# A change to a kernel

A Trainium2 kernel in Tile for eight cores. Each change is traced through the code before it is run; then its result is given, and at the end why.

## The inputs

From the reference program:

~~~python
kernel_name = 'mk_flamingo_gated_d1_seqx_r4_d19e44'
~~~

The reference program's inputs, by name, type and shape, before any split over the cores:

~~~text
x: bfloat16 [4, 512, 256]
ctx_768: bfloat16 [4, 1024, 192]
g_xattn: bfloat16 [1]
g_ffn: bfloat16 [1]
L0_xattn_Wq: bfloat16 [256, 256]
L0_xattn_bq: bfloat16 [256]
L0_xattn_Wk: bfloat16 [192, 256]
L0_xattn_bk: bfloat16 [256]
L0_xattn_Wv: bfloat16 [192, 256]
L0_xattn_bv: bfloat16 [256]
L0_xattn_Wo: bfloat16 [256, 256]
L0_xattn_bo: bfloat16 [256]
L0_ffn_norm_weight: bfloat16 [256]
L0_ffn_router_w: bfloat16 [8, 256]
L0_ffn_sw1: bfloat16 [256, 1024]
L0_ffn_sb1: bfloat16 [1024]
L0_ffn_sw2: bfloat16 [1024, 256]
L0_ffn_sb2: bfloat16 [256]
L0_ffn_ew1: bfloat16 [8, 256, 1024]
L0_ffn_eb1: bfloat16 [8, 1024]
L0_ffn_ew2: bfloat16 [8, 1024, 256]
L0_ffn_eb2: bfloat16 [8, 256]
~~~

## The kernel

This version passes the check below.

~~~python
import itertools
import concourse.bass as bass
import concourse.tile as tile
from concourse import mybir
from concourse.masks import make_identity
BF = mybir.dt.bfloat16
F32 = mybir.dt.float32
I32 = mybir.dt.int32
U32 = mybir.dt.uint32
ACT = mybir.ActivationFunctionType
ALU = mybir.AluOpType
X = mybir.AxisListType.X
SCORE_LIMIT = 64.0
WHY = "the values are counts of at most 256 selected slots"
def input_shard_spec():
    return {
        "x": (("core_a", "core_b"), "hbm", None),
        "ctx_768": (("core_a", "core_b"), None, None),
    }
def kernel(tc, ins, outs):
    nc = tc.nc
    P = 128
    PE, AC, DV, PL = (mybir.EngineType.PE, mybir.EngineType.Activation, mybir.EngineType.DVE,
                      mybir.EngineType.Pool)
    V, A, G, T = nc.vector, nc.scalar, nc.gpsimd, nc.tensor
    with (
        tc.sbuf_pool(name="const", bufs=1) as cp,
        tc.sbuf_pool(name="wts", bufs=1) as wp,
        tc.sbuf_pool(name="work", bufs=1) as sb,
        tc.sbuf_pool(name="pp", bufs=6) as pp,
        tc.sbuf_pool(name="rot", bufs=3) as rot,
        tc.sbuf_pool(name="sl", bufs=1) as sl,
        tc.psum_pool(name="ps_s", bufs=2) as ps_s,
        tc.psum_pool(name="ps_o", bufs=1) as ps_o,
        tc.psum_pool(name="ps_h", bufs=2) as ps_h,
        tc.psum_pool(name="ps_m", bufs=1) as ps_m,
        tc.block(schedule_with_timeline_sim=True),
    ):
        x_sb = sb.tile([P, 2, 256], BF, name="x_sb")
        nc.sync.dma_start(out=x_sb[:], in_=ins["x"][0].rearrange("(t p) d -> p t d", p=P))
        ctx_sb = sb.tile([P, 8, 192], BF, name="ctx_sb")
        for n in range(2):
            nc.sync.dma_start(out=ctx_sb[:, 4 * n:4 * n + 4, :],
                              in_=ins["ctx_768"][0].rearrange("(p j) d -> p j d", j=8)[:, 4 * n:4 * n + 4, :])
        wk = cp.tile([96, 2, 256], BF, name="wk")
        nc.sync.dma_start(out=wk[:], in_=ins["L0_xattn_Wk"][:].rearrange("(k p) n -> p k n", p=96))
        brow0 = cp.tile([4, P], BF, name="brow0")
        nc.sync.dma_start(out=brow0[0:2, :], in_=ins["L0_xattn_bq"][:].rearrange("(r c) -> r c", c=P))
        nc.sync.dma_start(out=brow0[2:4, :], in_=ins["L0_xattn_bk"][:].rearrange("(r c) -> r c", c=P))
        wq = cp.tile([P, 2, 256], BF, name="wq")
        nc.sync.dma_start(out=wq[:], in_=ins["L0_xattn_Wq"][:].rearrange("(k p) n -> p k n", p=P))
        wv = cp.tile([96, 2, 256], BF, name="wv")
        nc.sync.dma_start(out=wv[:], in_=ins["L0_xattn_Wv"][:].rearrange("(k p) n -> p k n", p=96))
        gb = cp.tile([P, 2], BF, name="gb")
        nc.sync.dma_start(out=gb[:, 0:1], in_=ins["g_xattn"][:].partition_broadcast(P))
        nc.sync.dma_start(out=gb[:, 1:2], in_=ins["g_ffn"][:].partition_broadcast(P))
        brow = cp.tile([P, P], BF, name="brow")
        NB_SB1, NB_EB2, NB_BO, NB_BV, NB_SB2, NB_NW = 64, 72, 88, 90, 92, 94
        wo = cp.tile([P, 2, 280], BF, name="wo")
        rw8 = cp.tile([8, 256], BF, name="rw8")
        eb8 = cp.tile([8, 256], BF, name="eb8")
        nc.sync.dma_start(out=brow[NB_BO:NB_BO + 2, :], in_=ins["L0_xattn_bo"][:].rearrange("(r c) -> r c", c=P))
        nc.sync.dma_start(out=brow[NB_BV:NB_BV + 2, :], in_=ins["L0_xattn_bv"][:].rearrange("(r c) -> r c", c=P))
        nc.sync.dma_start(out=brow[NB_SB2:NB_SB2 + 2, :], in_=ins["L0_ffn_sb2"][:].rearrange("(r c) -> r c", c=P))
        nc.sync.dma_start(out=brow[NB_NW:NB_NW + 2, :],
                          in_=ins["L0_ffn_norm_weight"][:].rearrange("(r c) -> r c", c=P))
        nc.sync.dma_start(out=brow[0:64, :], in_=ins["L0_ffn_eb1"][:].rearrange("e (r c) -> (e r) c", c=P))
        nc.sync.dma_start(out=brow[64:72, :], in_=ins["L0_ffn_sb1"][:].rearrange("(r c) -> r c", c=P))
        nc.sync.dma_start(out=brow[72:88, :], in_=ins["L0_ffn_eb2"][:].rearrange("e (r c) -> (e r) c", c=P))
        nc.sync.dma_start(out=rw8[:], in_=ins["L0_ffn_router_w"][:, :])
        nc.sync.dma_start(out=eb8[:], in_=ins["L0_ffn_eb2"][:, :])
        nc.sync.dma_start(out=wo[:, :, 0:256], in_=ins["L0_xattn_Wo"][:].rearrange("(k p) n -> p k n", p=P))
        w1 = [wp.tile([P, 2, 1024], BF, name=f"w1_{e}") for e in range(9)]
        w2 = [wp.tile([P, 8, 256], BF, name=f"w2_{e}") for e in range(9)]
        nc.sync.dma_start(out=w1[8][:], in_=ins["L0_ffn_sw1"][:].rearrange("(k p) n -> p k n", p=P))
        nc.sync.dma_start(out=w2[8][:], in_=ins["L0_ffn_sw2"][:].rearrange("(k p) n -> p k n", p=P))
        for e in range(8):
            nc.sync.dma_start(out=w1[e][:], in_=ins["L0_ffn_ew1"][e].rearrange("(k p) n -> p k n", p=P))
            nc.sync.dma_start(out=w2[e][:], in_=ins["L0_ffn_ew2"][e].rearrange("(k p) n -> p k n", p=P))
        man0 = tc.manual_schedule(engines={PE, DV, PL})
        man0.__enter__()
        warm = sb.tile([P, 1], F32, name="warm")
        wz = cp.tile([P, 256], BF, name="wz")
        V.memset(wz[:], 0.0)
        V.memset(warm[:], 0.0)
        A.activation(warm[:], warm[:], ACT.Exp)
        V.memset(brow[96:P, :], 0.0)
        zl = cp.tile([P, 280], BF, name="zl")
        V.memset(zl[:], 0.0)
        mhalf = cp.tile([P, 1], F32, name="mhalf")
        G.memset(mhalf[:], -0.5)
        ident = cp.tile([P, P], BF, name="ident")
        make_identity(nc, ident[:])
        hm = cp.tile([P, 8], F32, name="hm")
        G.memset(hm[:], 1.0)
        G.affine_select(out=hm[:], in_=hm[:], compare_op=ALU.is_ge, fill=0.0, base=0,
                        pattern=[[-16, 8]], channel_multiplier=1)
        G.affine_select(out=hm[:], in_=hm[:], compare_op=ALU.is_ge, fill=0.0, base=15,
                        pattern=[[16, 8]], channel_multiplier=-1)
        iota8 = cp.tile([P, 8], F32, name="iota8")
        G.iota(iota8[:], pattern=[[1, 8]], base=0, channel_multiplier=0, allow_small_or_imprecise_dtypes=True)
        va = sb.tile([P, 8, 16, 17], BF, name="va")
        G.memset(va[:, :, :, 16:17], 1.0)
        wu_ps = ps_s.tile([P, 1024], F32, tag="S", name="wu_ps")
        for i in range(12):
            T.matmul(wu_ps[:, 0:256], lhsT=wz[:, 0:P], rhs=wz[:], start=True, stop=True)
        st = sb.tile([P, 2, 6], F32, name="st")
        mv = sb.tile([P, 2, 2], F32, name="mv")
        rstd = sb.tile([P, 2], F32, name="rstd")
        xh = sb.tile([P, 2, 256], BF, name="xh")
        def ln_stats(t):
            V.bn_stats(out=st[:, t, :], in_=x_sb[:, t, :])
            V.bn_aggr(out=mv[:, t, :], in_=st[:, t, :])
            V.tensor_scalar_add(out=rstd[:, t:t + 1], in0=mv[:, t, 1:2], scalar1=1e-5)
            G.tensor_tensor(out=rstd[:, t:t + 1], in0=rstd[:, t:t + 1], in1=mhalf[:], op=ALU.pow)
        def x_hat(t):
            V.tensor_scalar(out=xh[:, t, :], in0=x_sb[:, t, :], scalar1=mv[:, t, 0:1], scalar2=rstd[:, t:t + 1],
                            op0=ALU.subtract, op1=ALU.mult)
        ln_stats(0)
        x_hat(0)
        cT = sb.tile([96, 2, 1024], BF, name="cT")
        def c_tr(n, k):
            c_ps = (ps_h, ps_s)[n].tile([96, 512], BF, tag="hS"[n], name="c_ps")
            for j in range(4):
                T.transpose(c_ps[:, j * P:(j + 1) * P], ctx_sb[:, n * 4 + j, k * 96:(k + 1) * 96], ident[:])
            return c_ps
        def c_out(n, k, c_ps):
            (A.copy, V.tensor_copy)[k](out=cT[:, k, n * 512:(n + 1) * 512], in_=c_ps[:])
        kT = sb.tile([P, 2, 1024], BF, name="kT")
        qT = sb.tile([P, 2, 256], BF, name="qT")
        qz = sb.tile([P, 2, 16, P], BF, name="qz")
        bt = cp.tile([P, 4], F32, name="bt")
        def k_half(m, n, eng):
            k_ps = ps_h.tile([P, 512], F32, tag="h", name="k_ps")
            for k in range(2):
                T.matmul(k_ps[:], lhsT=wk[:, k, m * P:(m + 1) * P], rhs=cT[:, k, n * 512:(n + 1) * 512],
                         start=(k == 0), stop=(k == 1))
            if eng is A:
                A.activation(kT[:, m, n * 512:(n + 1) * 512], k_ps[:], ACT.Identity, bias=bt[:, 2 + m:3 + m])
            else:
                V.tensor_scalar_add(out=kT[:, m, n * 512:(n + 1) * 512], in0=k_ps[:], scalar1=bt[:, 2 + m:3 + m])
        xT = sb.tile([P, 2, 2, P], BF, name="xT")
        def x_tr(t):
            xT_ps = ps_m.tile([P, 2, P], BF, tag="m", name="xT_ps")
            for k in range(2):
                T.transpose(xT_ps[:, k, :], xh[:, t, k * P:(k + 1) * P], ident[:])
            V.tensor_copy(out=xT[:, t, :, :], in_=xT_ps[:])
        def q_proj(t, m):
            q_ps = ps_m.tile([P, P], F32, tag="m", name="q_ps")
            for k in range(2):
                T.matmul(q_ps[:], lhsT=wq[:, k, m * P:(m + 1) * P], rhs=xT[:, t, k, :], start=(k == 0), stop=(k == 1))
            V.tensor_scalar_add(out=qT[:, m, t * P:(t + 1) * P], in0=q_ps[:], scalar1=bt[:, m:m + 1])
        last_mask = [None]
        def q_mask(t, h, eng):
            last_mask[0] = eng.tensor_scalar_mul(out=qz[:, t, h, :], in0=qT[:, h // 8, t * P:(t + 1) * P],
                                  scalar1=hm[:, h % 8:h % 8 + 1])
        first_v = None
        def v_proj(g):
            nonlocal first_v
            pool, tag = ((ps_o, "o"), (ps_m, "m"), (ps_h, "h"), (ps_h, "h"))[g]
            v_ps = pool.tile([P, 2, 256], F32, tag=tag, name="v_ps")
            for j in range(2):
                for k in range(2):
                    T.matmul(v_ps[:, j, :], lhsT=cT[:, k, (g * 2 + j) * P:(g * 2 + j + 1) * P], rhs=wv[:, k, :],
                             start=(k == 0), stop=(k == 1))
            first_v = V.tensor_copy(out=va[:, g * 2:g * 2 + 2, :, 0:16],
                                    in_=v_ps[:].rearrange("p j (h d) -> p j h d", d=16))
        c00 = c_tr(0, 0)
        c_out(0, 0, c00)
        c01 = c_tr(0, 1)
        c_out(0, 1, c01)
        c10 = c_tr(1, 0)
        c_out(1, 0, c10)
        x_tr(0)
        c11 = c_tr(1, 1)
        bt_ps = ps_o.tile([P, 4], BF, tag="o", name="bt_ps")
        T.transpose(bt_ps[:], brow0[:], ident[0:4, 0:4])
        c_out(1, 1, c11)
        V.tensor_copy(out=bt[:], in_=bt_ps[:])
        k_half(0, 0, A)
        q_proj(0, 0)
        q_mask(0, 0, V)
        q_mask(0, 1, V)
        k_half(0, 1, A)
        v_proj(0)
        iota_c = cp.tile([P, 256], BF, name="iota_c")
        G.iota(iota_c[:], pattern=[[1, 256]], base=0, channel_multiplier=0, allow_small_or_imprecise_dtypes=True)
        iota_b = cp.tile([P, P], BF, name="iota_b")
        G.iota(iota_b[:], pattern=[[1, P]], base=1, channel_multiplier=0, allow_small_or_imprecise_dtypes=True)
        tri = cp.tile([P, P], BF, name="tri")
        G.memset(tri[:], 1.0)
        G.affine_select(out=tri[:], in_=tri[:], compare_op=ALU.is_ge, fill=0.0, base=-1,
                        pattern=[[1, P]], channel_multiplier=-1)
        ones = cp.tile([P, P], BF, name="ones")
        last_const = G.memset(ones[:], 1.0)
        o_tiles = {}
        first_exp = []
        last_s = [None]
        def scores(t, h):
            m = h // 8
            s_ps = ps_s.tile([P, 8, P], F32, tag="S", name="s_ps")
            for j in range(8):
                last_s[0] = T.matmul(s_ps[:, j, :], lhsT=kT[:, m, j * P:(j + 1) * P], rhs=qz[:, t, h, :], start=True, stop=True)
            p_sb = pp.tile([P, 8, P], BF, tag="p", name="p_sb")
            first_exp.append(A.activation(p_sb[:], s_ps[:], ACT.Exp, scale=0.25))
            return p_sb
        zeroth = [scores(0, 0), scores(0, 1)]
        s_mark = last_s[0]
        v_proj(1)
        ln_stats(1)
        man0.__exit__(None, None, None)
        q_mask(0, 2, V)
        for h in range(3, 8):
            q_mask(0, h, G)
        def av(t, h, p_sb):
            if h == 0:
                o_tiles[t] = (ps_o, ps_m)[t].tile([P, 280], F32, tag="om"[t], name="o_ps")
                T.matmul(o_tiles[t][:, 0:272], lhsT=zl[:, 0:P], rhs=zl[:, 0:272], start=True, stop=False,
                         skip_group_check=True)
            for j in range(8):
                T.matmul(o_tiles[t][:, h * 17:(h + 1) * 17], lhsT=p_sb[:, j, :], rhs=va[:, j, h, :], start=False,
                         stop=(h == 15 and j == 7), skip_group_check=True)
        at = sb.tile([P, 2, 256], BF, name="at")
        rl = sb.tile([P, 2, 16], F32, name="rl")
        aT = sb.tile([P, 2, 2, P], BF, name="aT")
        def norm_heads(t, half):
            ov = o_tiles[t][:, 0:272].rearrange("p (h d) -> p h d", d=17)[:, half * 8:half * 8 + 8, :]
            V.reciprocal(out=rl[:, t, half * 8:half * 8 + 8], in_=ov[:, :, 16])
            V.tensor_mul(out=at[:, t, half * P:(half + 1) * P].rearrange("p (h d) -> p h d", d=16),
                         in0=ov[:, :, 0:16],
                         in1=rl[:, t, half * 8:half * 8 + 8].unsqueeze(2).to_broadcast([P, 8, 16]))
        def select(t, half):
            V.copy_predicated(out=at[:, t, half * P:(half + 1) * P], mask=slow[:].to_broadcast([P, P]),
                              data=slow_at[:, t, half * P:(half + 1) * P])
        def attention(t, hooks, ps):
            done = 0
            for h in range(16):
                for f in hooks.get(h, ()):
                    f()
                if h + 2 < 16:
                    ps.append(scores(t, h + 2))
                with tc.issue_after(last_s[0].ins):
                    while done < h - (1 if h < 8 else 0):
                        av(t, done, ps[done])
                        done += 1
            av(t, 15, ps[15])
        def rest_q():
            k_half(1, 0, V)
            q_proj(0, 1)
            for h in range(8, 16):
                q_mask(0, h, G)
            yield
            k_half(1, 1, V)
            x_hat(1)
            yield
            x_tr(1)
            yield
            for m in range(2):
                q_proj(1, m)
            for h in range(16):
                q_mask(1, h, G)
        tg = cp.tile([P, 2], F32, name="tg")
        btf = cp.tile([P, 72], F32, name="btf")
        colb = cp.tile([P, 4], BF, name="colb")
        nwb = cp.tile([P, 2, 256], F32, name="nwb")
        rwf = cp.tile([8, 256], F32, name="rwf")
        r3 = cp.tile([8, 3, 256], BF, name="r3")
        rw3 = cp.tile([P, 2, 24], BF, name="rw3")
        woT = cp.tile([P, 2, 256], BF, name="woT")
        wrf = cp.tile([P, 2, 8], F32, name="wrf")
        xb = sb.tile([P, 2, 256], F32, name="xb")
        lb = sb.tile([P, 8], F32, name="lb")
        xrT = sb.tile([P, 2, 256], BF, name="xrT")
        lx = sb.tile([P, 3, 8], F32, name="lx")
        def weight_work():
            with tc.issue_after(first_exp[0].ins):
                A.activation(tg[:], gb[:], ACT.Exp, scale=2.0)
            V.tensor_scalar_add(out=tg[:], in0=tg[:], scalar1=1.0)
            V.reciprocal(out=tg[:], in_=tg[:])
            V.tensor_scalar(out=tg[:], in0=tg[:], scalar1=-2.0, scalar2=1.0, op0=ALU.mult, op1=ALU.add)
            xr_ps = ps_h.tile([P, 2, 2, P], BF, tag="h", name="xr_ps")
            for t in range(2):
                for k in range(2):
                    T.transpose(xr_ps[:, k, t, :], x_sb[:, t, k * P:(k + 1) * P], ident[:])
            V.tensor_copy(out=xrT[:], in_=xr_ps[:].rearrange("p k t c -> p k (t c)"))
            yield
            bc_ps = ps_h.tile([P, P], BF, tag="h", name="bc_ps")
            T.transpose(bc_ps[:], brow[:], ident[:])
            V.tensor_copy(out=btf[:], in_=bc_ps[:, 0:72])
            V.tensor_copy(out=colb[:], in_=bc_ps[:, NB_BO:NB_BO + 4])
            nw_ps = ps_h.tile([P, 4, P], F32, tag="h", name="nw_ps")
            for i, r in enumerate((NB_NW, NB_NW + 1, NB_SB2, NB_SB2 + 1)):
                T.matmul(nw_ps[:, i, :], lhsT=ident[:, r:r + 1].to_broadcast([P, P]), rhs=brow[:], start=True, stop=True)
            V.tensor_copy(out=nwb[:], in_=nw_ps[:].rearrange("p (a b) c -> p a (b c)", a=2))
            yield
            V.tensor_mul(out=rwf[:], in0=rw8[:], in1=nwb[0:8, 0, :])
            for i in range(3):
                V.tensor_copy(out=r3[:, i, :], in_=rwf[:])
                if i < 2:
                    V.tensor_sub(out=rwf[:], in0=rwf[:], in1=r3[:, i, :])
            r3_ps = ps_h.tile([P, 2, 3, 8], BF, tag="h", name="r3_ps")
            for k in range(2):
                for i in range(3):
                    T.transpose(r3_ps[:, k, i, :], r3[:, i, k * P:(k + 1) * P], ident[0:8, 0:8])
            V.tensor_copy(out=rw3[:], in_=r3_ps[:].rearrange("p k i e -> p k (i e)"))
            yield
            lx_ps = ps_h.tile([P, 3, 24], F32, tag="h", name="lx_ps")
            for i in range(3):
                for k in range(2):
                    T.matmul(lx_ps[:, i, :], lhsT=(xrT[:, k, i * P:(i + 1) * P] if i < 2 else ones[:]), rhs=rw3[:, k, :],
                             start=(k == 0), stop=(k == 1))
            V.reduce_sum(out=lx[:], in_=lx_ps[:].rearrange("p a (i e) -> p a e i", i=3), axis=X)
            wT_ps = ps_h.tile([P, 2, 2, P], BF, tag="h", name="wT_ps")
            for o in range(2):
                for k in range(2):
                    T.transpose(wT_ps[:, o, k, :], wo[:, k, o * P:(o + 1) * P], ident[:])
            V.tensor_copy(out=woT[:], in_=wT_ps[:].rearrange("p o k c -> p o (k c)"))
            yield
            wr_ps = ps_h.tile([P, 2, 24], F32, tag="h", name="wr_ps")
            for k in range(2):
                for o in range(2):
                    T.matmul(wr_ps[:, k, :], lhsT=woT[:, o, k * P:(k + 1) * P], rhs=rw3[:, o, :], start=(o == 0),
                             stop=(o == 1))
            V.reduce_sum(out=wrf[:], in_=wr_ps[:].rearrange("p k (i e) -> p k e i", i=3), axis=X)
            for i in range(3):
                V.tensor_copy(out=wo[:, :, 256 + 8 * i:264 + 8 * i], in_=wrf[:])
                if i < 2:
                    V.tensor_sub(out=wrf[:], in0=wrf[:], in1=wo[:, :, 256 + 8 * i:264 + 8 * i])
        def weight_late():
            be_ps = ps_h.tile([P, 280], F32, tag="h", name="be_ps")
            for k in range(2):
                T.matmul(be_ps[:], lhsT=colb[:, 2 + k:3 + k].to_broadcast([P, P]), rhs=wo[:, k, :], start=(k == 0), stop=False,
                         skip_group_check=True)
            for k in range(2):
                T.matmul(be_ps[:, 256:280], lhsT=colb[:, k:k + 1].to_broadcast([P, P]), rhs=rw3[:, k, :], start=False, stop=False,
                         skip_group_check=True)
                T.matmul(be_ps[:, k * P:(k + 1) * P], lhsT=ident[:, NB_BO + k:NB_BO + k + 1].to_broadcast([P, P]),
                         rhs=brow[:], start=False, stop=(k == 1), skip_group_check=True)
            for t in range(2):
                V.scalar_tensor_tensor(out=xb[:, t, :], in0=be_ps[:, 0:256], scalar=tg[:, 0:1], in1=x_sb[:, t, :],
                                       op0=ALU.mult, op1=ALU.add)
            V.reduce_sum(out=lb[:], in_=be_ps[:, 256:280].rearrange("p (i e) -> p e i", i=3), axis=X)
            for t in range(2):
                V.scalar_tensor_tensor(out=lx[:, t, :], in0=lb[:], scalar=tg[:, 0:1], in1=lx[:, t, :],
                                       op0=ALU.mult, op1=ALU.add)
        slow = sb.tile([P, 1], I32, name="slow")
        slow_at = sb.tile([P, 2, 256], BF, name="slow_at")
        slow_v = []
        def guard():
            blk = cp.tile([P, 8, 16], BF, name="blk")
            with tc.issue_after(first_v.ins):
                V.tensor_copy(out=blk[:], in_=hm[:].unsqueeze(2).to_broadcast([P, 8, 16]))
            am = sb.tile([P, 2, 2], F32, name="am")
            V.tensor_reduce(out=am[:, 0, :], in_=kT[:], axis=X, op=ALU.max, apply_absolute_value=True)
            V.tensor_reduce(out=am[:, 1, :], in_=qT[:], axis=X, op=ALU.max, apply_absolute_value=True)
            ab = sb.tile([P, 2], BF, name="ab")
            V.tensor_mul(out=ab[:], in0=am[:, 0, :], in1=am[:, 1, :])
            bd_ps = ps_m.tile([P, 2], F32, tag="m", name="bd_ps")
            T.matmul(bd_ps[:], lhsT=blk[:].rearrange("p a b -> p (a b)"), rhs=ab[:], start=True, stop=True)
            yield
            ok = sb.tile([P, 2], BF, name="ok")
            V.tensor_scalar(out=ok[:], in0=bd_ps[:], scalar1=0.25, scalar2=SCORE_LIMIT, op0=ALU.mult, op1=ALU.is_le)
            ok_ps = ps_m.tile([P, 1], F32, tag="m", name="ok_ps")
            for m in range(2):
                T.matmul(ok_ps[:], lhsT=ones[:], rhs=ok[:, m:m + 1], start=(m == 0), stop=(m == 1))
            V.tensor_scalar(out=slow[:], in0=ok_ps[:], scalar1=255.5, scalar2=None, op0=ALU.is_lt)
            yield
            _, val = nc.values_load_multi_w_load_instructions(
                slow[0:1, 0:1], min_val=0, max_val=1, skip_runtime_bounds_check_because="the value is a comparison's result")
            slow_v.append(val[0])
        rq, ww, gd = rest_q(), weight_work(), guard()
        def step(g):
            def go():
                with tc.issue_after(last_s[0].ins):
                    next(g, None)
            return go
        def v_late(g):
            with tc.issue_after(s_mark.ins):
                v_proj(g)
        attention(0, {0: [lambda: v_late(2)], 1: [lambda: v_late(3)], 2: [step(rq)], 3: [step(rq)], 4: [step(rq)],
                      5: [step(rq), step(ww)], 6: [step(ww)], 7: [step(ww)], 8: [step(gd)], 9: [step(ww)],
                      10: [step(gd)], 11: [step(ww)], 12: [step(gd)]}, zeroth)
        for g in (rq, ww, gd):
            assert next(g, g) is g
        x2 = sb.tile([P, 2, 256], F32, name="x2")
        xc = sb.tile([P, 2, 256], F32, name="xc")
        nb = sb.tile([P, 2, 256], BF, name="nb")
        nT = sb.tile([P, 2, 2, P], BF, name="nT")
        mm = sb.tile([P, 2, 2, 8], BF, name="mm")
        gm = sb.tile([P, 2, 2, 8], BF, name="gm")
        ci = sb.tile([P, 2, 2, 8], I32, name="ci")
        pk = sb.tile([P, 2, 8], F32, name="pk")
        pos = sb.tile([P, 2, 2], F32, name="pos")
        w12 = sb.tile([P, 2, 2], F32, name="w12")
        def sm(shape, dt, name, t):
            return sb.tile(shape, dt, name=f"{name}{t}")
        nb_op = {}
        def post(t, pool, tag, mpool, mtag):
            if t == 0:
                a_ps = pool.tile([P, P], BF, tag=tag, name="a_ps")
                T.transpose(a_ps[:], at[:, t, P:256], ident[:])
                V.tensor_copy(out=aT[:, t, 1, :], in_=a_ps[:])
            else:
                norm_heads(1, 1)
                select(1, 1)
                a_ps = pool.tile([P, 2, P], BF, tag=tag, name="a_ps")
                for k in range(2):
                    T.transpose(a_ps[:, k, :], at[:, t, k * P:(k + 1) * P], ident[:])
                V.tensor_copy(out=aT[:, t, :, :], in_=a_ps[:])
            yield
            y_ps = mpool.tile([P, 280], F32, tag=mtag, name="y_ps")
            for k in range(2):
                T.matmul(y_ps[:], lhsT=aT[:, t, k, :], rhs=wo[:, k, :], start=(k == 0), stop=(k == 1))
            V.scalar_tensor_tensor(out=x2[:, t, :], in0=y_ps[:, 0:256], scalar=tg[:, 0:1], in1=xb[:, t, :],
                                   op0=ALU.mult, op1=ALU.add)
            st2 = sm([P, 6], F32, "st2", t)
            mv2 = sm([P, 2], F32, "mv2", t)
            lg = sm([P, 8], F32, "lg", t)
            V.bn_stats(out=st2[:], in_=x2[:, t, :])
            V.reduce_sum(out=lg[:], in_=y_ps[:, 256:280].rearrange("p (i e) -> p e i", i=3), axis=X)
            V.bn_aggr(out=mv2[:], in_=st2[:])
            V.scalar_tensor_tensor(out=lg[:], in0=lg[:], scalar=tg[:, 0:1], in1=lx[:, t, :], op0=ALU.mult, op1=ALU.add)
            V.scalar_tensor_tensor(out=lg[:], in0=lx[:, 2, :], scalar=mv2[:, 0:1], in1=lg[:], op0=ALU.mult,
                                   op1=ALU.subtract, reverse1=True)
            u2 = sm([P, 1], F32, "u2", t)
            r2 = sm([P, 1], F32, "r2", t)
            V.tensor_scalar(out=u2[:], in0=mv2[:, 1:2], scalar1=1e-5, scalar2=1e-8, op0=ALU.add, op1=ALU.mult)
            mx = sm([P, 8], F32, "mx", t)
            ix = sm([P, 8], U32, "ix", t)
            V.max(out=mx[:], in_=lg[:])
            V.tensor_add(out=u2[:], in0=u2[:], in1=mv2[:, 1:2])
            G.tensor_tensor(out=r2[:], in0=u2[:], in1=mhalf[:], op=ALU.pow)
            V.max_index(out=ix[:], in_max=mx[:], in_values=lg[:])
            i8 = iota8[:].unsqueeze(1).to_broadcast([P, 2, 8])
            ib = ix[:, 0:2].unsqueeze(2).to_broadcast([P, 2, 8])
            V.tensor_tensor(out=mm[:, t, :, :], in0=i8, in1=ib, op=ALU.is_equal)
            V.tensor_tensor(out=gm[:, t, :, :], in0=i8, in1=ib, op=ALU.is_gt)
            mk = sm([P, 8], F32, "mk", t)
            mko = V.tensor_add(out=mk[:], in0=mm[:, t, 0, :], in1=mm[:, t, 1, :])
            with tc.issue_after(mko.ins):
                V.scalar_tensor_tensor(out=xc[:, t, :], in0=x2[:, t, :], scalar=mv2[:, 0:1], in1=nwb[:, 0, :],
                                       op0=ALU.subtract, op1=ALU.mult)
            yield
            r_ps = pool.tile([P, 3, 8], F32, tag=tag, name="r_ps")
            for i, (l, r) in enumerate(((ones, mm), (tri, mm), (ones, gm))):
                for k in range(2):
                    T.matmul(r_ps[:, i, :], lhsT=l[:], rhs=r[:, t, k, :], start=(k == 0), stop=(k == 1))
            V.tensor_scalar_max(out=ci[0:1, t, 0, :], in0=r_ps[0:1, 0, :], scalar1=1.0)
            V.scalar_tensor_tensor(out=pk[:, t, :], in0=r_ps[:, 1, :], scalar=1.0, in1=mk[:], op0=ALU.add, op1=ALU.mult)
            V.tensor_copy(out=ci[0:1, t, 1, :], in_=r_ps[0:1, 2, :])
            rk = sm([P, 3, 8], F32, "rk", t)
            V.tensor_copy(out=rk[:], in_=r_ps[:])
            nb_op[t] = V.tensor_scalar_mul(out=nb[:, t, :], in0=xc[:, t, :], scalar1=r2[:])
            yield
            n_ps = pool.tile([P, 2, P], BF, tag=tag, name="n_ps")
            for k in range(2):
                T.transpose(n_ps[:, k, :], nb[:, t, k * P:(k + 1) * P], ident[:])
            if t == 1:
                A.copy(out=nT[:, t, :, :], in_=n_ps[:])
            else:
                V.tensor_copy(out=nT[:, t, :, :], in_=n_ps[:])
            tmp = sm([P, 2, 8], F32, "tmp", t)
            V.tensor_add(out=rk[:, 0, :], in0=rk[:, 1, :], in1=rk[:, 2, :])
            V.tensor_mul(out=tmp[:], in0=mm[:, t, :, :], in1=rk[:, 0, :].unsqueeze(1).to_broadcast([P, 2, 8]))
            V.reduce_sum(out=pos[:, t, :], in_=tmp[:], axis=X)
            w = w12[:, t, :]
            nr = sm([P, 1], F32, "nr", t)
            V.tensor_scalar_mul(out=nr[:], in0=r2[:], scalar1=-1.0)
            A.activation(w, mx[:, 0:2], ACT.Exp, scale=nr[:])
        x2b = sb.tile([P, 2, 256], F32, name="x2b")
        mine = [sb.tile([P, 256], BF, name=f"mine{t}") for t in range(2)]
        every = [sb.tile([P, 8, 256], BF, name=f"every{t}") for t in range(2)]
        Ge = sb.tile([P, 2, 8, P], BF, name="Ge")
        Xe = sb.tile([P, 2, 8, 2, P], BF, name="Xe")
        eoS = [sb.tile([P, 8, 2, P], BF, name=f"eoS{t}") for t in range(2)]
        with tc.issue_after(last_mask[0].ins):
            G.memset(slow_at[:], 0.0)
        for t in range(2):
            with tc.issue_after(last_mask[0].ins):
                G.memset(eoS[t][:], 0.0)
        eoT = [sb.tile([P, 2, 384], BF, name=f"eoT{t}") for t in range(2)]
        GT = sb.tile([P, 2, 2, P], BF, name="GT")
        wdT = sb.tile([8, 2, P], BF, name="wdT")
        eo = sb.tile([P, 2, 2, 256], BF, name="eo")
        hS = sb.tile([P, 2, 8, P], BF, name="hS")
        def shared_l1(t, g, ev):
            h_ps = ps_h.tile([P, 4, P], F32, tag="h", name="h_ps")
            for jj in range(4):
                j = g * 4 + jj
                for k in range(2):
                    T.matmul(h_ps[:, jj, :], lhsT=w1[8][:, k, j * P:(j + 1) * P], rhs=nT[:, t, k, :],
                             start=(k == 0), stop=(k == 1))
            for jj in range(4):
                j = g * 4 + jj
                b = btf[:, NB_SB1 + j:NB_SB1 + j + 1]
                if ev is A:
                    A.activation(hS[:, t, j, :], h_ps[:, jj, :], ACT.Relu, bias=b)
                else:
                    V.tensor_scalar(out=hS[:, t, j, :], in0=h_ps[:, jj, :], scalar1=b, scalar2=0.0, op0=ALU.add,
                                    op1=ALU.max)
        def shared_l2(t):
            y_ps = bank([P, 256], "ysh_ps")
            for j in range(8):
                T.matmul(y_ps[:], lhsT=hS[:, t, j, :], rhs=w2[8][:, j, :], start=(j == 0), stop=(j == 7))
            with tc.issue_after(relu_op[0].ins):
                V.scalar_tensor_tensor(out=x2b[:, t, :], in0=nwb[:, 1, :], scalar=tg[:, 1:2], in1=x2[:, t, :],
                                       op0=ALU.mult, op1=ALU.add)
            V.scalar_tensor_tensor(out=x2b[:, t, :], in0=y_ps[:], scalar=tg[:, 1:2], in1=x2b[:, t, :],
                                   op0=ALU.mult, op1=ALU.add)
        def gather(t, evs, e2s=range(4)):
            for e2 in e2s:
                x_ps = ps_h.tile([P, 2, 2, P], F32, tag="h", name="x_ps")
                for i in range(2):
                    e = 2 * e2 + i
                    V.tensor_scalar(out=Ge[:, t, e, :], in0=iota_b[:], scalar1=pk[:, t, e:e + 1], scalar2=None,
                                    op0=ALU.is_equal)
                    for k in range(2):
                        T.matmul(x_ps[:, i, k, :], lhsT=nb[:, t, k * P:(k + 1) * P], rhs=Ge[:, t, e, :], start=True,
                                 stop=True)
                if evs[e2 % 2] is A:
                    A.copy(out=Xe[:, t, 2 * e2:2 * e2 + 2, :, :], in_=x_ps[:])
                else:
                    V.tensor_copy(out=Xe[:, t, 2 * e2:2 * e2 + 2, :, :], in_=x_ps[:])
        regs = {}
        def load_counts(t):
            _, cnt = nc.values_load_multi_w_load_instructions(
                ci[0:1, t, 0, :], engines=[PE, DV, AC], min_val=1, max_val=P,
                skip_runtime_bounds_check_because=WHY)
            _, offs = nc.values_load_multi_w_load_instructions(
                ci[0:1, t, 1, :], engines=[PL], min_val=0, max_val=256,
                skip_runtime_bounds_check_because=WHY)
            if t == 1:
                _, last = nc.values_load_multi_w_load_instructions(
                    ci[0:1, t, 1, 6:8], engines=[DV], min_val=0, max_val=256,
                    skip_runtime_bounds_check_because=WHY)
                offs = offs[:6] + last
            r = {"off": offs}
            for name, eng, base, step in (("pe_r", T, 0, []), ("pe_b", T, 8, None), ("dv_2", V, 0, [(P, 2)]),
                                          ("dv_4", V, 8, [(P, 4)]), ("ac_4", A, 0, [(P, 4)]) if t == 0 else ("ac_1", A, 0, [])):
                r[name] = [eng.shape_register(16 * t + base + e) for e in range(8)]
                for g in range(2):
                    es = range(4 * g, 4 * g + 4)
                    eng.move_shape([r[name][e] for e in es],
                                   [[(0, cnt[e])] if step is None else [(1, cnt[e])] + step for e in es])
            if t == 1:
                r["ac_4"] = {7: A.shape_register(8)}
                A.move_shape([r["ac_4"][7]], [[(1, cnt[7]), (P, 4)]])
            regs[t] = r
        def bias_dyn(t, out, r, e):
            T.matmul(out.shape_from_register(regs[t]["pe_r"][e]), lhsT=brow[:],
                     rhs=ident[:, r:r + 1].to_broadcast([P, P]).shape_from_register(regs[t]["pe_b"][e]),
                     start=True, stop=False)
        hid = {}
        banks = itertools.cycle(((ps_m, "m"), (ps_o, "o")))
        def bank(shape, name):
            pool, tag = next(banks)
            return pool.tile(shape, F32, tag=tag, name=name)
        relu_op = [None]
        def expert_l1(t, e, ev, col=False):
            r = regs[t]
            n = r["pe_r"][e]
            h = hid[t, e] = rot.tile([P, 8, P], BF, tag=f"hR{t}", name="hR")
            h_ps = ps_s.tile([P, 8, P], F32, tag="S", name="h_ps")
            for j in range(8):
                if j >= 4 or not col:
                    bias_dyn(t, h_ps[:, j, :], e * 8 + j, e)
                for k in range(2):
                    T.matmul(h_ps[:, j, :].shape_from_register(n), lhsT=w1[e][:, k, j * P:(j + 1) * P],
                             rhs=Xe[:, t, e, k, :].shape_from_register(n), start=(j < 4 and col and k == 0), stop=(k == 1))
            if ev is not A:
                relu_op[0] = V.tensor_scalar_max(out=h[:, 4:8, :].shape_from_register(r["dv_4"][e]),
                                    in0=h_ps[:, 4:8, :].shape_from_register(r["dv_4"][e]), scalar1=0.0)
            if not col:
                A.activation(h[:, 0:4, :].shape_from_register(r["ac_4"][e]),
                             h_ps[:, 0:4, :].shape_from_register(r["ac_4"][e]), ACT.Relu)
            for j in range(4 if col else 0):
                A.activation(h[:, j, :].shape_from_register(r["ac_1"][e]),
                             h_ps[:, j, :].shape_from_register(r["ac_1"][e]), ACT.Relu,
                             bias=btf[:, e * 8 + j:e * 8 + j + 1])
            if ev is A:
                A.activation(h[:, 4:8, :].shape_from_register(r["ac_4"][e]),
                             h_ps[:, 4:8, :].shape_from_register(r["ac_4"][e]), ACT.Relu)
        def expert_l2(t, e, copy):
            r = regs[t]
            n = r["pe_r"][e]
            h = hid[t, e]
            eo_ps = bank([P, 2, P], "eo_ps")
            for oh in range(2):
                for j in range(8):
                    T.matmul(eo_ps[:, oh, :].shape_from_register(n), lhsT=w2[e][:, j, oh * P:(oh + 1) * P],
                             rhs=h[:, j, :].shape_from_register(n), start=(j == 0), stop=(j == 7))
            V.tensor_copy(out=eoS[t][:, e, :, :].shape_from_register(r["dv_2"][e]),
                          in_=eo_ps[:].shape_from_register(r["dv_2"][e]))
            copy.tensor_copy(out=eoT[t][:, :, bass.ds(r["off"][e], P)], in_=eoS[t][:, e, :, :])
        sel = {}
        def weights(t):
            g12 = sm([P, 2, 256], BF, "g12", t)
            wd = sm([P, 2, 8], BF, "wd", t)
            w, nr = w12[:, t, :], sm([P, 1], F32, "nrw", t)
            V.tensor_scalar_add(out=w, in0=w, scalar1=1.0)
            V.reciprocal(out=w, in_=w)
            V.scalar_tensor_tensor(out=nr[:], in0=w12[:, t, 0:1], scalar=1e-6, in1=w12[:, t, 1:2], op0=ALU.add,
                                   op1=ALU.add)
            V.reciprocal(out=nr[:], in_=nr[:])
            V.tensor_scalar_mul(out=w, in0=w, scalar1=nr[:])
            V.tensor_mul(out=wd[:], in0=mm[:, t, :, :], in1=w12[:, t, :].unsqueeze(2).to_broadcast([P, 2, 8]))
            for i in range(2):
                V.tensor_scalar(out=g12[:, i, :], in0=iota_c[:], scalar1=pos[:, t, i:i + 1],
                                scalar2=w12[:, t, i:i + 1], op0=ALU.is_equal, op1=ALU.mult)
            sel[t] = (g12, wd)
        def combine_w(t):
            g12, wd = sel[t]
            gt_ps = ps_h.tile([P, 3, P], F32, tag="h", name="gt_ps")
            for i in range(2):
                T.matmul(gt_ps[0:8, 2, :], lhsT=wd[:, i, :], rhs=ident[:], start=(i == 0), stop=(i == 1))
            for c in range(2):
                for i in range(2):
                    T.matmul(gt_ps[:, c, :], lhsT=g12[:, i, c * P:(c + 1) * P], rhs=ident[:], start=(i == 0),
                             stop=(i == 1))
            V.tensor_copy(out=GT[:, t, :, :], in_=gt_ps[:, 0:2, :])
            V.tensor_copy(out=wdT[:, t, :], in_=gt_ps[0:8, 2, :])
        def combine_t(t):
            et_ps = ps_h.tile([P, 2, 256], BF, tag="h", name="et_ps")
            for c in range(2):
                for oh in range(2):
                    T.transpose(et_ps[:, c, oh * P:(oh + 1) * P], eoT[t][:, oh, c * P:(c + 1) * P], ident[:])
            V.tensor_copy(out=eo[:, t, :, :], in_=et_ps[:])
        def combine_y(t):
            y_ps = bank([P, 256], "yr_ps")
            T.matmul(y_ps[:], lhsT=wdT[:, t, :], rhs=eb8[:], start=True, stop=False)
            for c in range(2):
                T.matmul(y_ps[:], lhsT=GT[:, t, c, :], rhs=eo[:, t, c, :], start=False, stop=(c == 1))
            V.scalar_tensor_tensor(out=mine[t][:], in0=y_ps[:], scalar=tg[:, 1:2], in1=x2b[:, t, :],
                                   op0=ALU.mult, op1=ALU.add)
        ov = outs[0].rearrange("b (hf t p) d -> p (b hf) t d", hf=2, t=2, p=P)
        def exchange(t):
            with tc.collective(replica_groups=[list(range(8))], shared_outs=[every[t][:]], sems=1) as cc:
                (recv,) = cc.sems
                cc.remote_dma_broadcast_einops(every[t][:], mine[t][:], remote_sem=recv, repeat="R p f -> S p R f")
                cc.wait_inc(recv, 16, acquire=[every[t][:]])
            for i, eng in enumerate((nc.sync, nc.scalar if t == 1 else nc.sync)):
                eng.dma_start(out=ov[:, 4 * i:4 * i + 4, t], in_=every[t][:, 4 * i:4 * i + 4, :])
        def exchange_halves(t):
            rows = [slice(0, 64), slice(64, P)]
            with tc.collective(replica_groups=[list(range(8))], shared_outs=[every[t][r] for r in rows], sems=2) as cc:
                for r, sem in zip(rows, cc.sems):
                    cc.remote_dma_broadcast_einops(every[t][r], mine[t][r], remote_sem=sem, repeat="R p f -> S p R f")
                for r, sem in zip(rows, cc.sems):
                    cc.wait_inc(sem, 16, acquire=[every[t][r]])
            for r, eng in zip(rows, (nc.sync, nc.scalar)):
                eng.dma_start(out=ov[r, :, t], in_=every[t][r])
        def tr_half0(t, pool, tag):
            a_ps = pool.tile([P, P], BF, tag=tag, name="a_ps")
            T.transpose(a_ps[:], at[:, t, 0:P], ident[:])
            V.tensor_copy(out=aT[:, t, 0, :], in_=a_ps[:])
        first = [scores(1, 0), scores(1, 1)]
        with tc.issue_after(last_s[0].ins):
            weight_late()
        with tc.If(slow_v[0] != 0):
            with tc.For_i(0, 2, 1) as tt:
                with tc.For_i(0, 2, 1) as gg:
                    with tc.For_i(0, 8, 1) as hh:
                        f_ps = ps_s.tile([P, 1024], F32, tag="S", name="f_ps")
                        for n in range(2):
                            T.matmul(f_ps[:, n * 512:(n + 1) * 512],
                                     lhsT=qz[:].rearrange("p t h c -> p (t h) c")[:, bass.ds(tt * 16 + gg * 8 + hh, 1), :].rearrange(
                                         "p a b -> p (a b)"),
                                     rhs=kT[:, bass.ds(gg, 1), n * 512:(n + 1) * 512].rearrange("p a b -> p (a b)"), start=True, stop=True)
                        f_sc = sl.tile([P, 1024], F32, name="f_sc")
                        f_mx = sl.tile([P, 1], F32, name="f_mx")
                        f_l = sl.tile([P, 1], F32, name="f_l")
                        V.tensor_scalar(out=f_sc[:], in0=f_ps[:], scalar1=0.25, scalar2=-10000.0, op0=ALU.mult,
                                        op1=ALU.max)
                        V.tensor_scalar_min(out=f_sc[:], in0=f_sc[:], scalar1=10000.0)
                        V.reduce_max(out=f_mx[:], in_=f_sc[:], axis=X)
                        V.tensor_scalar_mul(out=f_mx[:], in0=f_mx[:], scalar1=-1.0)
                        f_p = sl.tile([P, 8, P], BF, name="f_p")
                        A.activation(f_p[:].rearrange("p a b -> p (a b)"), f_sc[:], ACT.Exp, bias=f_mx[:],
                                     accum_out=f_l[:])
                        f_t = ps_h.tile([P, 8, P], BF, tag="h", name="f_t")
                        for j in range(8):
                            T.transpose(f_t[:, j, :], f_p[:, j, :], ident[:])
                        f_pt = sl.tile([P, 8, P], BF, name="f_pt")
                        V.tensor_copy(out=f_pt[:], in_=f_t[:])
                        f_o = ps_m.tile([P, 16], F32, tag="m", name="f_o")
                        for j in range(8):
                            T.matmul(f_o[:], lhsT=f_pt[:, j, :],
                                     rhs=va[:, j, bass.ds(gg * 8 + hh, 1), 0:16].rearrange("p a b -> p (a b)"),
                                     start=(j == 0), stop=(j == 7))
                        V.reciprocal(out=f_l[:], in_=f_l[:])
                        V.tensor_scalar_mul(out=slow_at[:].rearrange("p t c -> p (t c)")[:, bass.ds((tt * 16 + gg * 8 + hh) * 16, 16)], in0=f_o[:],
                                            scalar1=f_l[:])
        norm_heads(0, 0)
        select(0, 0)
        norm_heads(0, 1)
        select(0, 1)
        p0 = post(0, ps_h, "h", ps_o, "o")
        def behind(f):
            def go():
                with tc.issue_after(last_s[0].ins):
                    f()
            return go
        attention(1, {1: [behind(lambda: tr_half0(0, ps_h, "h"))], 2: [step(p0)], 3: [step(p0)], 7: [step(p0)],
                      9: [step(p0)], 10: [behind(lambda: gather(0, (V, V), (0,)))],
                      11: [behind(lambda: gather(0, (V, V), (1,)))], 12: [behind(lambda: gather(0, (V, V), (2,)))],
                      13: [behind(lambda: gather(0, (V, V), (3,))), lambda: norm_heads(1, 0), lambda: select(1, 0)]},
                  first)
        assert next(p0, p0) is p0
        weights(0)
        with tc.manual_schedule(engines={PE, AC}):
            load_counts(0)
            p1 = post(1, ps_h, "h", ps_o, "o")
            expert_l1(0, 0, A)
            next(p1)
            expert_l1(0, 1, A)
            next(p1)
            expert_l2(0, 0, G)
            expert_l1(0, 2, A)
            expert_l2(0, 1, G)
            shared_l1(0, 0, A)
            next(p1)
            expert_l1(0, 3, A)
            expert_l2(0, 2, G)
            list(p1)
            expert_l1(0, 4, A)
            expert_l2(0, 3, G)
            gather(1, (A, V), (0, 1))
            expert_l1(0, 5, A)
            expert_l2(0, 4, G)
            gather(1, (A, V), (2, 3))
            expert_l1(0, 6, V)
            expert_l2(0, 5, G)
            shared_l1(0, 1, A)
            expert_l1(0, 7, V)
            expert_l2(0, 6, G)
            load_counts(1)
            expert_l1(1, 0, V, True)
            expert_l2(0, 7, G)
            expert_l1(1, 1, V, True)
            combine_w(0)
            expert_l2(1, 0, G)
            with tc.issue_after(relu_op[0].ins):
                weights(1)
            expert_l1(1, 2, V, True)
            shared_l2(0)
            expert_l2(1, 1, G)
            combine_t(0)
            expert_l1(1, 3, V, True)
            shared_l1(1, 0, A)
            expert_l2(1, 2, G)
            expert_l1(1, 4, V, True)
            combine_y(0)
            shared_l1(1, 1, V)
            expert_l2(1, 3, G)
            expert_l1(1, 5, V, True)
            expert_l2(1, 4, G)
            expert_l1(1, 6, V, True)
            shared_l2(1)
            expert_l2(1, 5, G)
            expert_l1(1, 7, V)
            expert_l2(1, 6, V)
            combine_w(1)
            expert_l2(1, 7, V)
            combine_t(1)
            combine_y(1)
        exchange(0)
        exchange_halves(1)
~~~

## The check

Each version is built for the chip and then run in the instruction-level simulator with its race detector on. The run must end, and the outputs must be finite and agree with the reference within bounds. A version can fail by a data race, a semaphore race, a deadlock, NaN or inf, wrong values, a read of memory that it has not written, or a refusal by the build. The simulator fills memory that was never written with NaN and refuses most reads of bytes that still belong to an earlier tile. Tile gives a tile its slot at its first write; tiles of one tag take their slots in the order in which the code first writes them, while other ready work may be reordered; a deadlock over slots is found when the kernel is built.

## Change 1, to the kernel above

~~~diff
--- before.py
+++ after.py
@@ -507,6 +507,7 @@
                                        op0=ALU.mult, op1=ALU.add)
             V.scalar_tensor_tensor(out=x2b[:, t, :], in0=y_ps[:], scalar=tg[:, 1:2], in1=x2b[:, t, :],
                                    op0=ALU.mult, op1=ALU.add)
+        regs = {}
         def gather(t, evs, e2s=range(4)):
             for e2 in e2s:
                 x_ps = ps_h.tile([P, 2, 2, P], F32, tag="h", name="x_ps")
@@ -515,37 +516,43 @@
                     V.tensor_scalar(out=Ge[:, t, e, :], in0=iota_b[:], scalar1=pk[:, t, e:e + 1], scalar2=None,
                                     op0=ALU.is_equal)
                     for k in range(2):
-                        T.matmul(x_ps[:, i, k, :], lhsT=nb[:, t, k * P:(k + 1) * P], rhs=Ge[:, t, e, :], start=True,
-                                 stop=True)
+                        out, sel_e = x_ps[:, i, k, :], Ge[:, t, e, :]
+                        if t in regs:
+                            n = regs[t]["pe_r"][e]
+                            out, sel_e = out.shape_from_register(n), sel_e.shape_from_register(n)
+                        T.matmul(out, lhsT=nb[:, t, k * P:(k + 1) * P], rhs=sel_e, start=True, stop=True)
                 if evs[e2 % 2] is A:
                     A.copy(out=Xe[:, t, 2 * e2:2 * e2 + 2, :, :], in_=x_ps[:])
                 else:
                     V.tensor_copy(out=Xe[:, t, 2 * e2:2 * e2 + 2, :, :], in_=x_ps[:])
-        regs = {}
+        def load(t, row, es, engines):
+            _, v = nc.values_load_multi_w_load_instructions(
+                ci[0:1, t, row, es[0]:es[-1] + 1], engines=engines, min_val=1 - row, max_val=P if row == 0 else 256,
+                skip_runtime_bounds_check_because=WHY)
+            return v
+        def set_shapes(r, name, eng, first, cnt, step, es=range(8)):
+            r[name] = {e: eng.shape_register(first + i) for i, e in enumerate(es)}
+            for k in range(0, len(es), 4):
+                eng.move_shape([r[name][e] for e in es[k:k + 4]],
+                               [[(0, cnt[e])] if step is None else [(1, cnt[e])] + step for e in es[k:k + 4]])
+        def load_pe(t):
+            r = regs[t] = {}
+            cnt = load(t, 0, range(8), [PE])
+            set_shapes(r, "pe_r", T, 16 * t, cnt, [])
+            set_shapes(r, "pe_b", T, 16 * t + 8, cnt, None)
         def load_counts(t):
-            _, cnt = nc.values_load_multi_w_load_instructions(
-                ci[0:1, t, 0, :], engines=[PE, DV, AC], min_val=1, max_val=P,
-                skip_runtime_bounds_check_because=WHY)
-            _, offs = nc.values_load_multi_w_load_instructions(
-                ci[0:1, t, 1, :], engines=[PL], min_val=0, max_val=256,
-                skip_runtime_bounds_check_because=WHY)
+            r = regs[t]
+            cnt = load(t, 0, range(8), [DV, AC])
+            r["off"] = load(t, 1, range(8), [PL])
             if t == 1:
-                _, last = nc.values_load_multi_w_load_instructions(
-                    ci[0:1, t, 1, 6:8], engines=[DV], min_val=0, max_val=256,
-                    skip_runtime_bounds_check_because=WHY)
-                offs = offs[:6] + last
-            r = {"off": offs}
-            for name, eng, base, step in (("pe_r", T, 0, []), ("pe_b", T, 8, None), ("dv_2", V, 0, [(P, 2)]),
-                                          ("dv_4", V, 8, [(P, 4)]), ("ac_4", A, 0, [(P, 4)]) if t == 0 else ("ac_1", A, 0, [])):
-                r[name] = [eng.shape_register(16 * t + base + e) for e in range(8)]
-                for g in range(2):
-                    es = range(4 * g, 4 * g + 4)
-                    eng.move_shape([r[name][e] for e in es],
-                                   [[(0, cnt[e])] if step is None else [(1, cnt[e])] + step for e in es])
-            if t == 1:
-                r["ac_4"] = {7: A.shape_register(8)}
-                A.move_shape([r["ac_4"][7]], [[(1, cnt[7]), (P, 4)]])
-            regs[t] = r
+                r["off"] = r["off"][:6] + load(t, 1, range(6, 8), [DV])
+            set_shapes(r, "dv_2", V, 16 * t, cnt, [(P, 2)])
+            set_shapes(r, "dv_4", V, 16 * t + 8, cnt, [(P, 4)])
+            if t == 0:
+                set_shapes(r, "ac_4", A, 0, cnt, [(P, 4)])
+            else:
+                set_shapes(r, "ac_1", A, 16, cnt, [], range(7))
+                set_shapes(r, "ac_4", A, 8, cnt, [(P, 4)], range(7, 8))
         def bias_dyn(t, out, r, e):
             T.matmul(out.shape_from_register(regs[t]["pe_r"][e]), lhsT=brow[:],
                      rhs=ident[:, r:r + 1].to_broadcast([P, P]).shape_from_register(regs[t]["pe_b"][e]),
@@ -589,6 +596,9 @@
                 for j in range(8):
                     T.matmul(eo_ps[:, oh, :].shape_from_register(n), lhsT=w2[e][:, j, oh * P:(oh + 1) * P],
                              rhs=h[:, j, :].shape_from_register(n), start=(j == 0), stop=(j == 7))
+            if copy is None:
+                V.tensor_copy(out=eoT[t][:, :, bass.ds(r["off"][e], P)], in_=eo_ps[:])
+                return
             V.tensor_copy(out=eoS[t][:, e, :, :].shape_from_register(r["dv_2"][e]),
                           in_=eo_ps[:].shape_from_register(r["dv_2"][e]))
             copy.tensor_copy(out=eoT[t][:, :, bass.ds(r["off"][e], P)], in_=eoS[t][:, e, :, :])
@@ -620,11 +630,11 @@
             V.tensor_copy(out=GT[:, t, :, :], in_=gt_ps[:, 0:2, :])
             V.tensor_copy(out=wdT[:, t, :], in_=gt_ps[0:8, 2, :])
         def combine_t(t):
-            et_ps = ps_h.tile([P, 2, 256], BF, tag="h", name="et_ps")
             for c in range(2):
+                et_ps = ps_h.tile([P, 256], BF, tag="h", name="et_ps")
                 for oh in range(2):
-                    T.transpose(et_ps[:, c, oh * P:(oh + 1) * P], eoT[t][:, oh, c * P:(c + 1) * P], ident[:])
-            V.tensor_copy(out=eo[:, t, :, :], in_=et_ps[:])
+                    T.transpose(et_ps[:, oh * P:(oh + 1) * P], eoT[t][:, oh, c * P:(c + 1) * P], ident[:])
+                (V.tensor_copy, A.copy)[c * t](out=eo[:, t, c, :], in_=et_ps[:])
         def combine_y(t):
             y_ps = bank([P, 256], "yr_ps")
             T.matmul(y_ps[:], lhsT=wdT[:, t, :], rhs=eb8[:], start=True, stop=False)
@@ -708,6 +718,7 @@
         assert next(p0, p0) is p0
         weights(0)
         with tc.manual_schedule(engines={PE, AC}):
+            load_pe(0)
             load_counts(0)
             p1 = post(1, ps_h, "h", ps_o, "o")
             expert_l1(0, 0, A)
@@ -722,6 +733,7 @@
             expert_l1(0, 3, A)
             expert_l2(0, 2, G)
             list(p1)
+            load_pe(1)
             expert_l1(0, 4, A)
             expert_l2(0, 3, G)
             gather(1, (A, V), (0, 1))
@@ -760,7 +772,7 @@
             expert_l1(1, 7, V)
             expert_l2(1, 6, V)
             combine_w(1)
-            expert_l2(1, 7, V)
+            expert_l2(1, 7, None)
             combine_t(1)
             combine_y(1)
         exchange(0)
~~~

### Trace

1. The hunks, in order.
   - `regs = {}` moves above `gather`.
   - `gather` shapes its matmuls by `regs[t]["pe_r"][e]` once `t in regs`. This touches `x_ps` (tag "h", two slots), `Ge` and `Xe`.
   - `load_counts` is split into `load`, `set_shapes`, `load_pe` and a shorter `load_counts`, touching shape registers on PE, DVE and ACT and the rows of `ci`.
   - `expert_l2` gains a branch for `copy is None`, from `eo_ps` straight to `eoT`.
   - `combine_t` uses one "h" tile per `c`, and its second copy at t=1 goes to ScalarE.
   - `load_pe(0)` precedes `load_counts(0)`, and `load_pe(1)` follows `list(p1)`.
   - The last call becomes `expert_l2(1, 7, None)`.

2. Is every name in `regs` bound before use? `gather(0, ...)` runs as a hook in `attention(1, ...)`, before `load_pe(0)`, so `0 in regs` is false and it stays full width. `load_pe(1)` comes before `gather(1, (A, V), (0, 1))`, so both later gathers take the register path. `load_counts` fetches `regs[t]`, which `load_pe` created. `expert_l1(0, 0, A)` follows both loads for t=0. `expert_l1(1, 0, V, True)` follows `load_counts(1)`. All keys exist.

3. Are the counts written before `load_pe(1)` reads them? `ci[0:1, t, 0, :]` and row 1 are written in the third part of `post`, and `list(p1)` has exhausted the generator. The load is a tracked read of `ci`, so it follows that write. Its bounds are `min_val=1 - row`: 1 for counts and 0 for offsets, as in the earlier text.

4. Do register numbers collide? On PE, t=0 holds 0-7 and 8-15, and t=1 holds 16-23 and 24-31. DVE has the same ranges. ACT has 0-7 at t=0, then 16-22 for `ac_1` and 8 for `ac_4[7]`. Nothing overlaps.
   `range(7)` gives groups of four and three; `range(7, 8)` gives one. `ac_1` lacks key 7, but `expert_l1(1, 7, V)` has `col=False`, so its column loop is `range(0)` and it uses `ac_4[7]`. For e=0 to 6 at t=1, `ev` is V and `col` is True, so `ac_4` is not touched. Each use has its key.

5. Offsets: `r["off"][:6] + load(t, 1, range(6, 8), [DV])` gives eight entries, with 6 and 7 on DVE. `expert_l2(1, 6, V)` and the new V copy for e=7 both run on DVE. The engines match.

6. Which bytes does `gather(1)` write? The tile is `x_ps = ps_h.tile([P, 2, 2, P], F32, tag="h", ...)`: 2·2·128·4 = 2048 bytes per partition, one whole bank. The writer is `T.matmul(out, ..., rhs=sel_e, start=True, stop=True)` with `out.shape_from_register(n)`. `pe_r` was set by `move_shape` to `(1, cnt[e])`, so only `cnt[e]` columns run.
   The counts of one 128-row tile come from two choices per row: 256 over eight experts, 32 on average. With 32, the first trip e2=0, i=0, k=0 writes columns 0-31 of 128 in that block. The next three matmuls do likewise. The middle trip, e2=1, and the last, e2=3, repeat this on other slots.

7. Which bytes are read? `A.copy(out=Xe[:, t, 2 * e2:2 * e2 + 2, :, :], in_=x_ps[:])`, and the V form for odd e2, take all 512 columns. Does anything else write columns `cnt[e]` to 127 under `x_ps`? No memset of the tile exists, and `start=True` does not do it: the Trainium skill's PSUM page says `first_mm` clears has_written bits over the bank, not data, and bytes the matmul does not write keep their old contents.
   So the unwritten columns hold what an earlier "h" tile left, such as `h_ps` of `shared_l1(0, 0, A)` or `a_ps`, `r_ps` and `n_ps` of `post(1, ...)`. Those are other tiles' bytes.

8. Could the read be empty of such columns? That needs `cnt[e] = 128` for all eight experts, a total of 1024 against 256. It cannot occur, so at least one pair of blocks has unwritten columns whatever the routing.

9. Would the values matter? `expert_l1` reads `Xe[:, t, e, k, :].shape_from_register(n)`, only the first n columns, so the leftover never enters a result. Earlier "h" tiles, including full-width `x_ps` of t=0, have covered both slots, so the leftover is probably finite. That answers wrong values, not the read itself: the check refuses most reads of bytes that still belong to an earlier tile, used downstream or not.

10. The `copy is None` branch: `eo_ps` is `[P, 2, P]` F32, and both `oh` groups write n columns through `eo_ps[:, oh, :].shape_from_register(n)`. The new line reads `in_=eo_ps[:]`, all 256 columns. With n=32, columns 32-127 and 160-255 hold an earlier bank tile's bytes. The old path read only `cnt[e]` columns into `eoS`, which `G.memset(eoS[t][:], 0.0)` had filled.
    As to values, off[7]+cnt[7] is 256, so the tail lands at columns 256 and up, and `combine_t` stops at 255. It is the same kind of read again.

11. `combine_t`: each `et_ps` is 256 BF16, 512 bytes, written by two even-length transposes and then read whole. The index `c * t` picks ScalarE only for c=1, t=1. ScalarE may read PSUM and write SBUF `eo`. Two "h" slots serve the two tiles, and each copy follows its transposes in written order. No cycle forms.

12. The SBUF footprint is unchanged. The first faulty access is `in_=x_ps[:]` in `gather(1, (A, V), (0, 1))`, met on every schedule; the read of `eo_ps[:]` comes later. Results would otherwise stay right, so survival rests only on the simulator treating the shortened matmul as covering the tile. The forecast is a refused read of another tile's leftover bytes.

Verdict before the run: it reads memory that it has not written, or goes out of bounds (chance of passing: 17 in 100).

### Result

The version read memory that it had not written, or went out of bounds.

~~~text
concourse.bass_interp.WorkerFailure: Worker process crashed during simulation: 1 (exit code 1), 2 (exit code 1), 3 (exit code 1), 4 (exit code 1), 5 (exit code 1), 6 (exit code 1), 7 (exit code 1), 8 (exit code 1)
Worker 1 raised RuntimeError: Attempt to read data for psum tensor x_ps_1736 (id: 91) accessed memory that's potentially conflicting with
- h_ps_1576 (line 487, id: 84)
(The other workers' errors are in this exception's `raised`, and on stderr.)
~~~

## Trying a fix

Steps 7 and 10 found this fault. The message's `x_ps_1736` (id 91) is the `x_ps` tile of `gather(1, ...)`; `h_ps_1576` (line 487, id 84) left the bytes, likely from `shared_l1`. A repair must define the remaining columns or keep the read within the columns written; the full `eo_ps[:]` read needs the same.

~~~diff
--- before.py
+++ after.py
@@ -512,4 +512,6 @@
             for e2 in e2s:
                 x_ps = ps_h.tile([P, 2, 2, P], F32, tag="h", name="x_ps")
+                if t in regs:
+                    V.memset(x_ps[:], 0.0)
                 for i in range(2):
                     e = 2 * e2 + i
@@ -593,4 +595,6 @@
             h = hid[t, e]
             eo_ps = bank([P, 2, P], "eo_ps")
+            if copy is None:
+                V.memset(eo_ps[:], 0.0)
             for oh in range(2):
                 for j in range(8):
~~~

The memsets make every column belong to the new tile before the shortened matmuls overwrite their own; `start=True` clears bits and leaves the zeros. Spare `Xe` columns stay unused, and the last expert's zero tail lands from column 256 on. No space is added. The risks are the first write of these slots moving to DVE, which could disturb slot order, and a second hidden fault; both look small. Chance of passing: 84 in 100.

The patched version passed the check.

The pass confirms that `x_ps` and `eo_ps` are now wholly written before the whole-tile reads, which removes the read that the check refused. No result uses the columns that the memsets define, so the results are the same without them and the patch only quiets the check; the patched version was not run on a chip. The two memsets were not tested apart, so the need for the one on `eo_ps` is not proven. The matmuls into the `x_ps` tiles of `gather(1, ...)` and into the last expert's `eo_ps` now wait for a DVE memset. Every part of the change is kept.

## Why change 1 failed

The deciding rule is the check's own: most reads of bytes that still belong to an earlier tile are refused, these copies' among them, whether or not the values are used later.

Before the change, full-width matmuls wrote all of `x_ps`, and columns of `Ge` past the count gave zeros. `eo_ps` was read only through `dv_2`, at the width written.

The code suggests only the checker objects: no result takes the stale columns. Not run on a chip.

The trace in hindsight. The forecast was right. Steps 6 and 7 decided it, and the message confirms the kind of tile that step 7 offered first.

Step 8 holds: eight counts of 128 would need 1024, against 256 selections. Step 9's doubt is settled: the checker refuses the read even though the leftovers are unused. Step 12's remaining doubt, that a shortened matmul might count as covering the tile, is settled too.

Step 10's second read is supported by the code, but no run reached it unmended: the patched version defines `eo_ps` as well.

The average of 32 in step 6 is only illustrative; nothing rests on it.

To carry over. When a change narrows a PSUM write with a shape register, check that every later read of that tile stays within the columns written, or that the remaining columns are written first, even if they are never used downstream.
